# A change to a kernel

A Trainium2 kernel in raw Bass. Each change is traced through the code before it is run; then its result is given, and at the end why.

## The inputs

From the reference program:

~~~python
kernel_name = 'mk_cond_resid_d1_seqx_r2_7f8ea8'
_drawn_inputs = setup_inputs
def setup_inputs(seed: int=0):
    np.random.seed(seed)
    _w = jnp.asarray
    def _rec_inputs():
        import jax
        import jax.numpy as jnp
        _rk = jax.random.key(seed)
        x = -5.722e-05 + 0.9998 * jax.random.normal(jax.random.fold_in(_rk, 1), (2, 2048, 512), jnp.float32)
        _lenS = 2048 - jax.random.randint(jax.random.fold_in(_rk, 7), (2,), 0, max(1, 2048 // 4) + 1, jnp.int32)
        _lenS2 = 2048 - jax.random.randint(jax.random.fold_in(_rk, 8), (2,), 0, max(1, 2048 // 4) + 1, jnp.int32)
        cond_1024 = -0.0142567 + 1.00875 * jax.random.normal(jax.random.fold_in(_rk, 11), (2, 512), jnp.float32)
        return (x, cond_1024)
    x, cond_1024 = _rec_inputs()
    def _L0_cond_setup():
        import jax, jax.numpy as jnp
        import numpy as np
        MODEL_DIM = 512
        NUM_HEADS = 16
        HEAD_DIM = MODEL_DIM // NUM_HEADS
        BATCH = 16
        KEY_LEN = 2048
        key = jax.random.key(seed)
        ks = jax.random.split(key, 10)
        u = lambda k, shape: jax.random.uniform(k, shape, jnp.float32, -0.5, 0.5)
        return {'hidden_states': jax.random.normal(ks[0], (BATCH, 1, MODEL_DIM), jnp.float32), 'key_value_states': jax.random.normal(ks[1], (BATCH, KEY_LEN, MODEL_DIM), jnp.float32), 'Wq': u(ks[2], (MODEL_DIM, MODEL_DIM)), 'bq': u(ks[3], (MODEL_DIM,)), 'Wk': u(ks[4], (MODEL_DIM, MODEL_DIM)), 'bk': u(ks[5], (MODEL_DIM,)), 'Wv': u(ks[6], (MODEL_DIM, MODEL_DIM)), 'bv': u(ks[7], (MODEL_DIM,)), 'Wo': u(ks[8], (MODEL_DIM, MODEL_DIM)), 'bo': u(ks[9], (MODEL_DIM,))}
    _L0_cond_all = _L0_cond_setup()
    _L0_cond_in = {k: v for k, v in _L0_cond_all.items() if k in ('Wq', 'bq', 'Wk', 'bk', 'Wv', 'bv', 'Wo', 'bo')}
    del _L0_cond_all
    return {'x': x, 'cond_1024': cond_1024, 'L0_cond_Wq': _L0_cond_in['Wq'], 'L0_cond_bq': _L0_cond_in['bq'], 'L0_cond_Wk': _L0_cond_in['Wk'], 'L0_cond_bk': _L0_cond_in['bk'], 'L0_cond_Wv': _L0_cond_in['Wv'], 'L0_cond_bv': _L0_cond_in['bv'], 'L0_cond_Wo': _L0_cond_in['Wo'], 'L0_cond_bo': _L0_cond_in['bo']}
def setup_inputs(seed=0):
    import zlib
    import numpy as np
    out = dict(_drawn_inputs(seed))
    spreads = {}
    factors = {'L0_cond_bo': 5.945}
    for name, (base, spread) in spreads.items():
        noise = np.random.default_rng([zlib.crc32(name.encode()), seed]).standard_normal(out[name].shape)
        drawn = base * np.exp(spread * noise) if base else spread * noise
        out[name] = jnp.asarray(drawn.astype(out[name].dtype))
    for name, factor in factors.items():
        out[name] = (out[name] * factor).astype(out[name].dtype)
    return out
~~~

## The kernel

This version passes the check below.

~~~python
from contextlib import ExitStack
import numpy as np
import concourse.bass as bass
from concourse import mybir
P = 128
BATCH = 2
LEN = 2048
D = 512
HEADS = 16
HEAD_DIM = D // HEADS
KT = D // P
MT = D // P
NT = D // P
ROWS = 512
PER_BATCH = LEN // ROWS
CHUNKS = BATCH * PER_BATCH
REP = P // HEADS
CHUNK = KT * ROWS
WARM_UP = 9
SCALE = float(HEAD_DIM) ** -0.5
ROW_HI, ROW_LO, ROW_SMALL = 0, HEADS, 2 * HEADS
C_SELECT = 0
C_SAME = C_SELECT + P
C_HEAD = C_SAME + P
C_LO = C_HEAD + HEADS
C_FOLD = C_LO + 1
C_PAIR = C_FOLD + BATCH * HEADS
C_ALL = C_PAIR + BATCH
F32 = mybir.dt.float32
F32R = mybir.dt.float32r
ALU = mybir.AluOpType
ACT = mybir.ActivationFunctionType
def build(nc, x_t, wv_t, wo_t, wq_t, wk_t, cond_t, columns, constants, out_t):
    with ExitStack() as ctx:
        def sb(name, shape, dtype=F32):
            return ctx.enter_context(nc.sbuf_tensor(name, shape, dtype))
        def sem(name):
            return ctx.enter_context(nc.semaphore(name))
        x_all = sb("x_all", [P, CHUNKS * CHUNK])
        def staged(chunk):
            return x_all[:, chunk * CHUNK:(chunk + 1) * CHUNK].rearrange("p (t n) -> p t n", t=KT)
        wv_raw, wo_raw, wk_raw, wq_raw = (staged(c) for c in (4, 5, 6, 7))
        x_hi = sb("x_hi", [P, BATCH, KT, ROWS], F32R)
        x_lo = sb("x_lo", [P, BATCH, KT, ROWS], F32R)
        wv_hi = sb("wv_hi", [P, KT, D], F32R)
        wv_lo = sb("wv_lo", [P, KT, D], F32R)
        wo_hi = sb("wo_hi", [P, MT, D], F32R)
        wo_lo = sb("wo_lo", [P, MT, D], F32R)
        a_for_hi = sb("a_for_hi", [P, BATCH, KT, P], F32R)
        a_for_lo = sb("a_for_lo", [P, BATCH, KT, P], F32R)
        select = sb("select", [P, P], F32R)
        score_hi = sb("score_hi", [P, ROWS], F32R)
        score_parts = sb("score_parts", [P, ROWS], F32R)
        relu = sb("relu", [P, ROWS])
        attn = sb("attn", [P, ROWS])
        context = sb("context", [P, MT, ROWS])
        ctx_hi = sb("ctx_hi", [P, BATCH, MT, ROWS], F32R)
        ctx_lo = sb("ctx_lo", [P, BATCH, MT, ROWS], F32R)
        wq_hi, wq_lo = ctx_hi[:, 0, :, :], ctx_lo[:, 0, :, :]
        wk_hi, wk_lo = ctx_hi[:, 1, :, :], ctx_lo[:, 1, :, :]
        cond = sb("cond", [P, KT, BATCH])
        cond_parts = sb("cond_parts", [P, KT, P], F32R)
        q_rows = sb("q_rows", [P, D])
        warm = context[:, 0, :].bitcast(mybir.dt.bfloat16)
        cols = sb("cols", [P, 4, MT])
        const = sb("const", [P, C_ALL])
        q_sum = sb("q_sum", [P, MT, BATCH])
        q_heads = sb("q_heads", [P, MT, BATCH * HEADS])
        q_parts = sb("q_parts", [P, MT, P], F32R)
        a_rows = sb("a_rows", [P, D])
        bk_q = sb("bk_q", [P, MT, BATCH])
        c_score = sb("c_score", [P, BATCH])
        bq, bk, bv, bo = (cols[:, n, :] for n in range(4))
        def bank(name):
            return ctx.enter_context(nc.psum_tensor(name, [P, 512], F32))
        v_bank = [bank(f"v_bank{m}") for m in range(MT)]
        o_bank = [bank(f"o_bank{n}") for n in range(2)]
        score_bank = [bank(f"score_bank{b}") for b in range(BATCH)]
        a_psum = o_bank[1][:, 0:KT * BATCH * HEADS].rearrange("p (k n) -> p k n", k=KT)
        q_rows_psum, a_rows_psum = score_bank
        q_psum = o_bank[0][:, 64:64 + MT * BATCH].rearrange("p (m b) -> p m b", m=MT)
        c_psum = o_bank[0][:, 0:MT * BATCH].rearrange("p (m b) -> p m b", m=MT)
        wv_loaded = [sem(f"wv_loaded{k}") for k in range(KT)]
        x0_loaded = [sem(f"x0_loaded{k}") for k in range(KT)]
        small_loaded = sem("small_loaded")
        wq_loaded = [sem(f"wq_loaded{k}") for k in range(KT)]
        wk_loaded = [sem(f"wk_loaded{m}") for m in range(MT)]
        wo_loaded = sem("wo_loaded")
        x_loaded = sem("x_loaded")
        stored = sem("stored")
        wv_hi_ready, wv_lo_ready = sem("wv_hi_ready"), sem("wv_lo_ready")
        wo_hi_ready, wo_lo_ready = sem("wo_hi_ready"), sem("wo_lo_ready")
        warm_ready = sem("warm_ready")
        wk_hi_ready, wk_lo_ready = sem("wk_hi_ready"), sem("wk_lo_ready")
        wq_hi_ready, wq_lo_ready = sem("wq_hi_ready"), sem("wq_lo_ready")
        cond_hi_ready, cond_ready = sem("cond_hi_ready"), sem("cond_ready")
        q_rows_done, q_rows_ready, q_done = sem("q_rows_done"), sem("q_rows_ready"), sem("q_done")
        q_hi_ready, q_parts_ready = sem("q_hi_ready"), sem("q_parts_ready")
        a_rows_done, a_rows_ready = sem("a_rows_done"), sem("a_rows_ready")
        q_sum_ready, q_ready = sem("q_sum_ready"), sem("q_ready")
        a_done, c_done = sem("a_done"), sem("c_done")
        zeros_ready, a_hi_ready, a_ready = sem("zeros_ready"), sem("a_hi_ready"), sem("a_ready")
        c_ready, select_ready = sem("c_ready"), sem("select_ready")
        x0_hi_ready = sem("x0_hi_ready")
        x0_lo_ready = sem("x0_lo_ready")
        x_hi_ready = sem("x_hi_ready")
        x_lo_ready = sem("x_lo_ready")
        score_done, score_hi_ready, score_parts_ready = sem("score_done"), sem("score_hi_ready"), sem("score_parts_ready")
        spread_done, relu_ready, attn_ready = sem("spread_done"), sem("relu_ready"), sem("attn_ready")
        v_done, context_ready = sem("v_done"), sem("context_ready")
        ctx_hi_ready, ctx_lo_ready = sem("ctx_hi_ready"), sem("ctx_lo_ready")
        o_done, out_ready = sem("o_done"), sem("out_ready")
        def wait(eng, semaphore, count):
            if not isinstance(count, int) or count > 0:
                eng.wait_ge(semaphore, count)
        def x_chunk(c, first=0, tiles=KT):
            return x_all[:, bass.ds(c * CHUNK + first * ROWS, tiles * ROWS)]
        block = ctx.enter_context(nc.Block())
        @block.sync
        def _(sp):
            def x0_and_wv(k):
                sp.dma_start(x_chunk(0, k, 1), x_t[0, :, k * ROWS:(k + 1) * ROWS]).then_inc(x0_loaded[k], 16)
                sp.dma_start(wv_raw[:, k, :], wv_t[:, k, :]).then_inc(wv_loaded[k], 16)
            x0_and_wv(0)
            x0_and_wv(1)
            for to, of in ((cond[:, :, :], cond_t), (cols[:, :, :], columns), (const[:, :], constants)):
                sp.dma_start(to, of).then_inc(small_loaded, 16)
            for k in range(KT):
                sp.dma_start(wq_raw[:, k, :], wq_t[:, k, :]).then_inc(wq_loaded[k], 16)
            x0_and_wv(2)
            for m in range(MT):
                sp.dma_start(wk_raw[:, m, :], wk_t[:, m, :]).then_inc(wk_loaded[m], 16)
            x0_and_wv(3)
            sp.dma_start(x_chunk(1), x_t[1]).then_inc(x_loaded, 16)
            sp.dma_start(wo_raw, wo_t).then_inc(wo_loaded, 16)
            sp.wait_ge(wv_lo_ready, KT)
            sp.wait_ge(wo_lo_ready, MT)
            sp.wait_ge(wk_lo_ready, MT)
            with sp.Fori(2, CHUNKS) as c:
                sp.wait_ge(x_loaded, 16 * c - 16)
                sp.dma_start(x_chunk(c), x_t[bass.ds(c, 1)].rearrange("a p n -> (a p) n")).then_inc(x_loaded, 16)
            with sp.Fori(0, CHUNKS - 1) as c:
                sp.wait_ge(out_ready, NT * c + NT)
                sp.dma_start(out_t[bass.ds(c, 1)].rearrange("a p n -> (a p) n"), x_chunk(c)).then_inc(stored, 16)
            for n in range(NT):
                sp.wait_ge(out_ready, NT * (CHUNKS - 1) + n + 1)
                sp.dma_start(out_t[CHUNKS - 1, :, n * ROWS:(n + 1) * ROWS], x_chunk(CHUNKS - 1, n, 1)).then_inc(stored, 16)
            sp.wait_ge(stored, 16 * (CHUNKS - 1 + NT))
        @block.tensor
        def _(pe):
            def product(out, w_hi, w_lo, y_hi, y_lo, first, last):
                pe.matmul(out, w_hi, y_hi, start=first, stop=False)
                pe.matmul(out, w_hi, y_lo, start=False, stop=False)
                return pe.matmul(out, w_lo, y_hi, start=False, stop=last)
            def value_tile(b, m, k):
                at = slice(m * P, (m + 1) * P)
                return product(v_bank[m][:, :], wv_hi[:, k, at], wv_lo[:, k, at],
                               x_hi[:, b, k, :], x_lo[:, b, k, :], k == 0, k == KT - 1)
            def scores(c, b):
                wait(pe, x_lo_ready, KT * c)
                wait(pe, relu_ready, c - 1)
                bank = score_bank[b][:, :]
                for k in range(KT):
                    pe.matmul(bank, a_for_hi[:, b, k, :], x_hi[:, b, k, :], start=k == 0, stop=False)
                    mm = pe.matmul(bank, a_for_lo[:, b, k, :], x_lo[:, b, k, :], start=False, stop=k == KT - 1)
                mm.then_inc(score_done, 1)
            def values(c, b, m):
                wait(pe, context_ready, MT * (c - 1) + m + 1)
                for k in range(KT):
                    mm = value_tile(b, m, k)
                mm.then_inc(v_done, 1)
            def spread(c, b):
                wait(pe, score_parts_ready, c + 1)
                pe.matmul(score_bank[b][:, :], select[:, :], score_parts[:, :], start=True, stop=True).then_inc(spread_done, 1)
            def outputs(c, b):
                if isinstance(c, int) and c == 0:
                    pe.wait_ge(wo_lo_ready, MT)
                wait(pe, ctx_lo_ready, MT * c + MT)
                for n in range(NT):
                    wait(pe, out_ready, NT * c + n - 1)
                    at = slice(n * P, (n + 1) * P)
                    for m in range(MT):
                        mm = product(o_bank[n % 2][:, :], wo_hi[:, m, at], wo_lo[:, m, at],
                                     ctx_hi[:, b, m, :], ctx_lo[:, b, m, :], m == 0, m == MT - 1)
                    mm.then_inc(o_done, 1)
            def step(c, b):
                if not isinstance(c, int) or c > 1:
                    scores(c, b)
                values(c, b, 0)
                spread(c, b)
                for m in range(1, MT):
                    values(c, b, m)
                outputs(c - 1, 1 - b)
            def first_values(k, kinds=range(3)):
                for kind in kinds:
                    w, y = ((wv_hi, x_hi), (wv_hi, x_lo), (wv_lo, x_hi))[kind]
                    for part in ((x0_hi_ready, wv_hi_ready), (x0_lo_ready,), (wv_lo_ready,))[kind]:
                        pe.wait_ge(part, k + 1)
                    for m in range(MT):
                        last = k == KT - 1 and kind == 2
                        mm = pe.matmul(v_bank[m][:, :], w[:, k, m * P:(m + 1) * P], y[:, 0, k, :],
                                       start=k == 0 and kind == 0, stop=last)
                        if last:
                            mm.then_inc(v_done, 1)
            def rows(out, vectors, w_hi, w_lo, hi_ready, lo_ready):
                pe.wait_ge(hi_ready, KT)
                for k in range(KT):
                    pe.matmul(out[:, :], vectors[:, k, :], w_hi[:, k, :], start=k == 0, stop=False)
                pe.wait_ge(lo_ready, KT)
                for k in range(KT):
                    mm = pe.matmul(out[:, :], vectors[:, k, :], w_lo[:, k, :], start=False, stop=k == KT - 1)
                return mm
            pe.wait_ge(warm_ready, 1)
            for _ in range(WARM_UP):
                pe.matmul(o_bank[1][:, :], warm[:, 0:P], warm[:, 0:ROWS], start=True, stop=True)
            first_values(0)
            first_values(1)
            pe.wait_ge(cond_ready, 1)
            rows(q_rows_psum, cond_parts, wq_hi, wq_lo, wq_hi_ready, wq_lo_ready).then_inc(q_rows_done, 1)
            first_values(2, (0, 1))
            pe.wait_ge(q_rows_ready, 1)
            for m in range(MT):
                mm = pe.matmul(q_psum[:, m, :], q_rows[:, m * P:(m + 1) * P], const[:, C_PAIR:C_PAIR + BATCH],
                               start=True, stop=True)
            mm.then_inc(q_done, 1)
            first_values(2, (2,))
            pe.wait_ge(q_parts_ready, 1)
            rows(a_rows_psum, q_parts, wk_hi, wk_lo, wk_hi_ready, wk_lo_ready).then_inc(a_rows_done, 1)
            first_values(3, (0,))
            pe.wait_ge(a_rows_ready, 1)
            for k in range(KT):
                mm = pe.matmul(a_psum[:, k, :], a_rows[:, k * P:(k + 1) * P], const[:, C_FOLD:C_FOLD + BATCH * HEADS],
                               start=True, stop=True)
            mm.then_inc(a_done, 1)
            pe.matmul(c_psum, const[:, C_SAME:C_SAME + P], bk_q[:, :, :], start=True, stop=True).then_inc(c_done, 1)
            first_values(3, (1, 2))
            pe.wait_ge(a_ready, 3 * BATCH)
            scores(0, 0)
            scores(1, 1)
            pe.wait_ge(select_ready, 1)
            spread(0, 0)
            pe.wait_ge(c_ready, 1)
            step(1, 1)
            with pe.Fori(0, PER_BATCH - 1) as i:
                for b in range(BATCH):
                    step(2 * i + 2 + b, b)
            outputs(CHUNKS - 1, 1)
        @block.scalar
        def _(act):
            def first_hi(k):
                act.wait_ge(x0_loaded[k], 16)
                nc.scalar.copy(x_hi[:, 0, k, :], x_chunk(0, k, 1)).then_inc(x0_hi_ready, 1)
                act.wait_ge(wv_loaded[k], 16)
                nc.scalar.copy(wv_hi[:, k, :], wv_raw[:, k, :]).then_inc(wv_hi_ready, 1)
            first_hi(0)
            first_hi(1)
            for k in range(KT):
                act.wait_ge(wq_loaded[k], 16)
                nc.scalar.copy(wq_hi[:, k, :], wq_raw[:, k, :]).then_inc(wq_hi_ready, 1)
            first_hi(2)
            act.wait_ge(q_rows_done, 1)
            nc.scalar.copy(q_rows[:, :], q_rows_psum[:, :]).then_inc(q_rows_ready, 1)
            for m in range(MT):
                act.wait_ge(wk_loaded[m], 16)
                nc.scalar.copy(wk_hi[:, m, :], wk_raw[:, m, :]).then_inc(wk_hi_ready, 1)
            first_hi(3)
            act.wait_ge(a_rows_done, 1)
            nc.scalar.copy(a_rows[:, :], a_rows_psum[:, :]).then_inc(a_rows_ready, 1)
            def hi_of_x(c, b):
                act.wait_ge(x_loaded, 16 * c)
                wait(act, v_done, MT * (c - 1))
                nc.scalar.copy(x_hi[:, b, :, :].rearrange("p k n -> p (k n)"), x_chunk(c)).then_inc(x_hi_ready, 1)
            def round_scores(c, b):
                wait(act, score_done, c + 1)
                wait(act, score_parts_ready, c)
                nc.scalar.copy(score_hi[:, :], score_bank[b][:, :]).then_inc(score_hi_ready, 1)
            def relu_scores(c, b):
                wait(act, spread_done, c + 1)
                wait(act, attn_ready, c)
                nc.scalar.activation(relu[:, :], score_bank[b][:, :], ACT.Relu, bias=c_score[:, b:b + 1]).then_inc(relu_ready, 1)
            def hi_of_context(c, b, m):
                wait(act, context_ready, MT * c + m + 1)
                if m == 0:
                    wait(act, o_done, NT * (c - 1))
                nc.scalar.copy(ctx_hi[:, b, m, :], context[:, m, :]).then_inc(ctx_hi_ready, 1)
            hi_of_x(1, 1)
            round_scores(0, 0)
            act.wait_ge(c_ready, 1)
            relu_scores(0, 0)
            hi_of_context(0, 0, 0)
            round_scores(1, 1)
            for m in range(1, MT):
                hi_of_context(0, 0, m)
            act.wait_ge(wo_loaded, 16)
            for m in range(MT):
                nc.scalar.copy(wo_hi[:, m, :], wo_raw[:, m, :]).then_inc(wo_hi_ready, 1)
            relu_scores(1, 1)
            for m in range(MT):
                hi_of_context(1, 1, m)
            with act.Fori(0, PER_BATCH - 1) as i:
                for b in range(BATCH):
                    c = 2 * i + 2 + b
                    hi_of_x(c, b)
                    round_scores(c, b)
                    relu_scores(c, b)
                    for m in range(MT):
                        hi_of_context(c, b, m)
        @block.gpsimd
        def _(pool):
            nc.gpsimd.memset(a_for_hi[:, :, :, :].bitcast(F32), 0.0).then_inc(zeros_ready, 1)
            nc.gpsimd.memset(a_for_lo[:, :, :, :].bitcast(F32), 0.0).then_inc(zeros_ready, 1)
            nc.gpsimd.memset(cond_parts[:, :, :].bitcast(F32), 0.0).then_inc(zeros_ready, 1)
            nc.gpsimd.memset(q_parts[:, :, :].bitcast(F32), 0.0).then_inc(zeros_ready, 1)
            pool.wait_ge(small_loaded, 48)
            nc.gpsimd.tensor_copy(select[:, :], const[:, C_SELECT:C_SELECT + P]).then_inc(select_ready, 1)
        @block.vector
        def _(dve):
            def lo_part(to, of, hi):
                return nc.vector.tensor_tensor(to, of, hi.bitcast(F32), ALU.subtract)
            def first_lo(k):
                dve.wait_ge(x0_hi_ready, k + 1)
                lo_part(x_lo[:, 0, k, :], x_chunk(0, k, 1), x_hi[:, 0, k, :]).then_inc(x0_lo_ready, 1)
                dve.wait_ge(wv_hi_ready, k + 1)
                lo_part(wv_lo[:, k, :], wv_raw[:, k, :], wv_hi[:, k, :]).then_inc(wv_lo_ready, 1)
            nc.vector.memset(context[:, 0, :], 0.0).then_inc(warm_ready, 1)
            first_lo(0)
            first_lo(1)
            dve.wait_ge(small_loaded, 48)
            dve.wait_ge(zeros_ready, 4)
            nc.vector.tensor_copy(cond_parts[:, :, 0:BATCH], cond[:, :, :]).then_inc(cond_hi_ready, 1)
            dve.wait_ge(cond_hi_ready, 1)
            lo_part(cond_parts[:, :, BATCH:2 * BATCH], cond[:, :, :], cond_parts[:, :, 0:BATCH]).then_inc(cond_ready, 1)
            for k in range(KT):
                dve.wait_ge(wq_hi_ready, k + 1)
                lo_part(wq_lo[:, k, :], wq_raw[:, k, :], wq_hi[:, k, :]).then_inc(wq_lo_ready, 1)
            first_lo(2)
            dve.wait_ge(q_done, 1)
            nc.vector.tensor_tensor(q_sum[:, :, :], q_psum, bq.unsqueeze(2).to_broadcast([P, MT, BATCH]),
                                    ALU.add).then_inc(q_sum_ready, 1)
            dve.wait_ge(q_sum_ready, 1)
            nc.vector.scalar_tensor_tensor(
                out=q_heads[:, :, :].rearrange("p m (b h) -> p (m b) h", b=BATCH),
                in0=q_sum[:, :, :].rearrange("p m b -> p (m b)").unsqueeze(2).to_broadcast([P, MT * BATCH, HEADS]),
                scalar=SCALE, in1=const[:, C_HEAD:C_HEAD + HEADS].unsqueeze(1).to_broadcast([P, MT * BATCH, HEADS]),
                op0=ALU.mult, op1=ALU.mult).then_inc(q_ready, 1)
            dve.wait_ge(q_ready, 1)
            nc.vector.tensor_copy(q_parts[:, :, 0:BATCH * HEADS], q_heads[:, :, :]).then_inc(q_hi_ready, 1)
            dve.wait_ge(q_hi_ready, 1)
            lo_part(q_parts[:, :, BATCH * HEADS:2 * BATCH * HEADS], q_heads[:, :, :],
                    q_parts[:, :, 0:BATCH * HEADS]).then_inc(q_parts_ready, 1)
            nc.vector.scalar_tensor_tensor(
                out=bk_q[:, :, :], in0=q_sum[:, :, :], scalar=SCALE,
                in1=bk.unsqueeze(2).to_broadcast([P, MT, BATCH]), op0=ALU.mult, op1=ALU.mult).then_inc(q_ready, 1)
            for m in range(MT):
                dve.wait_ge(wk_hi_ready, m + 1)
                lo_part(wk_lo[:, m, :], wk_raw[:, m, :], wk_hi[:, m, :]).then_inc(wk_lo_ready, 1)
            first_lo(3)
            dve.wait_ge(a_done, 1)
            a_by_batch = a_psum.rearrange("p k (b h) -> p k b h", b=BATCH)
            for b in range(BATCH):
                twice = a_by_batch[:, :, b, :].unsqueeze(2).to_broadcast([P, KT, 2, HEADS])
                for to in (a_for_hi, a_for_lo):
                    nc.vector.tensor_copy(to[:, b, :, ROW_HI:ROW_LO + HEADS].rearrange("p k (s h) -> p k s h", s=2),
                                          twice).then_inc(a_ready, 1)
                dve.wait_ge(a_ready, 3 * b + 1)
                lo_part(a_for_hi[:, b, :, ROW_SMALL:ROW_SMALL + HEADS], a_by_batch[:, :, b, :],
                        a_for_hi[:, b, :, ROW_HI:ROW_HI + HEADS]).then_inc(a_ready, 1)
            dve.wait_ge(c_done, 1)
            nc.vector.tensor_reduce(c_score[:, :], c_psum.rearrange("p m b -> p b m"), mybir.AxisListType.X,
                                    ALU.add).then_inc(c_ready, 1)
            def split_scores(c, b):
                wait(dve, score_hi_ready, c + 1)
                wait(dve, spread_done, c)
                nc.vector.scalar_tensor_tensor(
                    out=score_parts[:, :], in0=score_hi[:, :].bitcast(F32), scalar=const[:, C_LO:C_LO + 1],
                    in1=score_bank[b][:, :], op0=ALU.mult, op1=ALU.add).then_inc(score_parts_ready, 1)
            def lo_of_context(c, b, m):
                wait(dve, ctx_hi_ready, MT * c + m + 1)
                lo_part(ctx_lo[:, b, m, :], context[:, m, :], ctx_hi[:, b, m, :]).then_inc(ctx_lo_ready, 1)
            def clip_scores(c):
                wait(dve, relu_ready, c + 1)
                nc.vector.tensor_scalar(attn[:, :], relu[:, :], 1.0, None, ALU.min).then_inc(attn_ready, 1)
                wait(dve, attn_ready, c + 1)
            def context_tile(c, b, m):
                wait(dve, v_done, MT * c + m + 1)
                nc.vector.scalar_tensor_tensor(
                    out=context[:, m, :], in0=v_bank[m][:, :], scalar=bv[:, m:m + 1], in1=attn[:, :],
                    op0=ALU.add, op1=ALU.mult).then_inc(context_ready, 1)
                if m >= 1:
                    lo_of_context(c, b, m - 1)
                if m == MT - 1:
                    lo_of_context(c, b, m)
            def step(c, b):
                split_scores(c, b)
                clip_scores(c)
                for m in range(MT):
                    context_tile(c, b, m)
            def add_output(c, n):
                wait(dve, o_done, NT * c + n + 1)
                x_tile = x_chunk(c, n, 1)
                nc.vector.scalar_tensor_tensor(
                    out=x_tile, in0=o_bank[n % 2][:, :], scalar=bo[:, n:n + 1], in1=x_tile,
                    op0=ALU.add, op1=ALU.add).then_inc(out_ready, 1)
            def lo_of_x(c, b, first, tiles):
                wait(dve, x_hi_ready, c)
                lo_part(x_lo[:, b, first:first + tiles, :], x_chunk(c, first, tiles),
                        x_hi[:, b, first:first + tiles, :]).then_inc(x_lo_ready, tiles)
            lo_of_x(1, 1, 0, KT)
            split_scores(0, 0)
            clip_scores(0)
            context_tile(0, 0, 0)
            context_tile(0, 0, 1)
            split_scores(1, 1)
            context_tile(0, 0, 2)
            context_tile(0, 0, 3)
            for m in range(MT):
                dve.wait_ge(wo_hi_ready, m + 1)
                lo_part(wo_lo[:, m, :], wo_raw[:, m, :], wo_hi[:, m, :]).then_inc(wo_lo_ready, 1)
            clip_scores(1)
            for m in range(MT):
                context_tile(1, 1, m)
            with dve.Fori(0, PER_BATCH - 1) as i:
                for b in range(BATCH):
                    c = 2 * i + 2 + b
                    add_output(c - 2, 0)
                    lo_of_x(c, b, 0, KT // 2)
                    add_output(c - 2, 1)
                    lo_of_x(c, b, KT // 2, KT // 2)
                    for n in range(2, NT):
                        add_output(c - 2, n)
                    step(c, b)
            for c in (CHUNKS - 2, CHUNKS - 1):
                for n in range(NT):
                    add_output(c, n)
def constant_columns():
    const = np.zeros((P, C_ALL), np.float32)
    p = np.arange(P)
    head = p // REP
    for first in (ROW_HI, ROW_LO, ROW_SMALL):
        const[first:first + HEADS, C_SELECT:C_SELECT + P] = np.arange(HEADS)[:, None] == head[None, :]
    const[:, C_SAME:C_SAME + P] = head[:, None] == head[None, :]
    const[:, C_HEAD:C_HEAD + HEADS] = head[:, None] == np.arange(HEADS)[None, :]
    const[ROW_LO:ROW_LO + HEADS, C_LO] = -1.0
    for first in (0, BATCH * HEADS):
        const[first:first + BATCH * HEADS, C_FOLD:C_FOLD + BATCH * HEADS] = np.eye(BATCH * HEADS)
    for first in (0, BATCH):
        const[first:first + BATCH, C_PAIR:C_PAIR + BATCH] = np.eye(BATCH)
    return const
def by_value_tile(w):
    w = w.reshape(HEADS, MT, REP, *w.shape[1:])
    return np.moveaxis(w, 1, 2).reshape(P, MT, *w.shape[3:])
def kernel(x, cond_1024, L0_cond_Wq, L0_cond_bq, L0_cond_Wk, L0_cond_bk, L0_cond_Wv, L0_cond_bv, L0_cond_Wo,
           L0_cond_bo):
    import concourse.bacc as bacc
    from concourse.bass_utils import run_bass_kernel_spmd
    x, cond, Wq, bq, Wk, bk, Wv, bv, Wo, bo = (
        np.asarray(a) for a in (x, cond_1024, L0_cond_Wq, L0_cond_bq, L0_cond_Wk, L0_cond_bk, L0_cond_Wv,
                                L0_cond_bv, L0_cond_Wo, L0_cond_bo))
    def in_by_out(w):
        w = by_value_tile(w).reshape(P, MT, KT, P)
        return w.transpose(3, 2, 1, 0).reshape(P, KT, D)
    laid = {
        "x_t": x.reshape(BATCH, PER_BATCH, ROWS, KT, P).transpose(1, 0, 4, 3, 2).reshape(CHUNKS, P, CHUNK),
        "wv_t": in_by_out(Wv),
        "wo_t": by_value_tile(Wo.T),
        "wq_t": in_by_out(Wq),
        "wk_t": by_value_tile(Wk),
        "cond_t": cond.reshape(BATCH, KT, P).transpose(2, 1, 0),
        "columns": np.stack([by_value_tile(bq), by_value_tile(bk), by_value_tile(bv), bo.reshape(NT, P).T], axis=1),
        "constants": constant_columns(),
    }
    laid = {name: np.ascontiguousarray(a) for name, a in laid.items()}
    nc = bacc.Bacc("TRN2", target_bir_lowering=False, num_devices=1)
    ins = [nc.dram_tensor(name, a.shape, mybir.dt.from_np(a.dtype), kind="ExternalInput").ap()
           for name, a in laid.items()]
    out = nc.dram_tensor("out_t", (CHUNKS, P, CHUNK), F32, kind="ExternalOutput").ap()
    build(nc, *ins, out)
    r = run_bass_kernel_spmd(nc, [laid], core_ids=[0])
    out = r.results[0]["out_t"].reshape(PER_BATCH, BATCH, P, NT, ROWS)
    return out.transpose(1, 0, 4, 3, 2).reshape(BATCH, LEN, D)
~~~

## The check

Each version is built for the chip and then run in the instruction-level simulator with its race detector on. The run must end, and the outputs must be finite and agree with the reference within bounds. A version can fail by a data race, a semaphore race, a deadlock, NaN or inf, wrong values, a read of memory that it has not written, or a refusal by the build. The simulator fills memory that was never written with NaN and refuses most reads of bytes that still belong to an earlier tile.

## Change 1, to the kernel above

~~~diff
--- before.py
+++ after.py
@@ -142,10 +142,15 @@
             with sp.Fori(0, CHUNKS - 1) as c:
                 sp.wait_ge(out_ready, NT * c + NT)
                 sp.dma_start(out_t[bass.ds(c, 1)].rearrange("a p n -> (a p) n"), x_chunk(c)).then_inc(stored, 16)
-            for n in range(NT):
+            for n in range(NT - 1):
                 sp.wait_ge(out_ready, NT * (CHUNKS - 1) + n + 1)
                 sp.dma_start(out_t[CHUNKS - 1, :, n * ROWS:(n + 1) * ROWS], x_chunk(CHUNKS - 1, n, 1)).then_inc(stored, 16)
-            sp.wait_ge(stored, 16 * (CHUNKS - 1 + NT))
+            for half in range(2):
+                sp.wait_ge(out_ready, NT * CHUNKS + half)
+                at = (NT - 1) * ROWS + half * ROWS // 2
+                sp.dma_start(out_t[CHUNKS - 1, :, at:at + ROWS // 2],
+                             x_all[:, bass.ds((CHUNKS - 1) * CHUNK + at, ROWS // 2)]).then_inc(stored, 16)
+            sp.wait_ge(stored, 16 * (CHUNKS + NT))
         @block.tensor
         def _(pe):
             def product(out, w_hi, w_lo, y_hi, y_lo, first, last):
@@ -172,11 +177,11 @@
             def spread(c, b):
                 wait(pe, score_parts_ready, c + 1)
                 pe.matmul(score_bank[b][:, :], select[:, :], score_parts[:, :], start=True, stop=True).then_inc(spread_done, 1)
-            def outputs(c, b):
+            def outputs(c, b, tiles=NT):
                 if isinstance(c, int) and c == 0:
                     pe.wait_ge(wo_lo_ready, MT)
                 wait(pe, ctx_lo_ready, MT * c + MT)
-                for n in range(NT):
+                for n in range(tiles):
                     wait(pe, out_ready, NT * c + n - 1)
                     at = slice(n * P, (n + 1) * P)
                     for m in range(MT):
@@ -232,19 +237,28 @@
                 mm = pe.matmul(a_psum[:, k, :], a_rows[:, k * P:(k + 1) * P], const[:, C_FOLD:C_FOLD + BATCH * HEADS],
                                start=True, stop=True)
             mm.then_inc(a_done, 1)
+            pe.wait_ge(q_ready, 2)
             pe.matmul(c_psum, const[:, C_SAME:C_SAME + P], bk_q[:, :, :], start=True, stop=True).then_inc(c_done, 1)
-            first_values(3, (1, 2))
+            first_values(3, (1,))
             pe.wait_ge(a_ready, 3 * BATCH)
             scores(0, 0)
             scores(1, 1)
             pe.wait_ge(select_ready, 1)
             spread(0, 0)
+            first_values(3, (2,))
             pe.wait_ge(c_ready, 1)
             step(1, 1)
             with pe.Fori(0, PER_BATCH - 1) as i:
                 for b in range(BATCH):
                     step(2 * i + 2 + b, b)
-            outputs(CHUNKS - 1, 1)
+            outputs(CHUNKS - 1, 1, NT - 1)
+            for half in range(2):
+                pe.wait_ge(out_ready, NT * CHUNKS - 2 - (1 - half))
+                at, cols_at = slice((NT - 1) * P, D), slice(half * ROWS // 2, (half + 1) * ROWS // 2)
+                for m in range(MT):
+                    mm = product(o_bank[1 - half][:, 0:ROWS // 2], wo_hi[:, m, at], wo_lo[:, m, at],
+                                 ctx_hi[:, 1, m, cols_at], ctx_lo[:, 1, m, cols_at], m == 0, m == MT - 1)
+                mm.then_inc(o_done, 1)
         @block.scalar
         def _(act):
             def first_hi(k):
@@ -258,11 +272,11 @@
                 act.wait_ge(wq_loaded[k], 16)
                 nc.scalar.copy(wq_hi[:, k, :], wq_raw[:, k, :]).then_inc(wq_hi_ready, 1)
             first_hi(2)
+            for m in range(MT):
+                act.wait_ge(wk_loaded[m], 16)
+                nc.scalar.copy(wk_hi[:, m, :], wk_raw[:, m, :]).then_inc(wk_hi_ready, 1)
             act.wait_ge(q_rows_done, 1)
             nc.scalar.copy(q_rows[:, :], q_rows_psum[:, :]).then_inc(q_rows_ready, 1)
-            for m in range(MT):
-                act.wait_ge(wk_loaded[m], 16)
-                nc.scalar.copy(wk_hi[:, m, :], wk_raw[:, m, :]).then_inc(wk_hi_ready, 1)
             first_hi(3)
             act.wait_ge(a_rows_done, 1)
             nc.scalar.copy(a_rows[:, :], a_rows_psum[:, :]).then_inc(a_rows_ready, 1)
@@ -334,6 +348,9 @@
                 dve.wait_ge(wq_hi_ready, k + 1)
                 lo_part(wq_lo[:, k, :], wq_raw[:, k, :], wq_hi[:, k, :]).then_inc(wq_lo_ready, 1)
             first_lo(2)
+            for m in range(MT):
+                dve.wait_ge(wk_hi_ready, m + 1)
+                lo_part(wk_lo[:, m, :], wk_raw[:, m, :], wk_hi[:, m, :]).then_inc(wk_lo_ready, 1)
             dve.wait_ge(q_done, 1)
             nc.vector.tensor_tensor(q_sum[:, :, :], q_psum, bq.unsqueeze(2).to_broadcast([P, MT, BATCH]),
                                     ALU.add).then_inc(q_sum_ready, 1)
@@ -351,9 +368,6 @@
             nc.vector.scalar_tensor_tensor(
                 out=bk_q[:, :, :], in0=q_sum[:, :, :], scalar=SCALE,
                 in1=bk.unsqueeze(2).to_broadcast([P, MT, BATCH]), op0=ALU.mult, op1=ALU.mult).then_inc(q_ready, 1)
-            for m in range(MT):
-                dve.wait_ge(wk_hi_ready, m + 1)
-                lo_part(wk_lo[:, m, :], wk_raw[:, m, :], wk_hi[:, m, :]).then_inc(wk_lo_ready, 1)
             first_lo(3)
             dve.wait_ge(a_done, 1)
             a_by_batch = a_psum.rearrange("p k (b h) -> p k b h", b=BATCH)
@@ -429,9 +443,16 @@
                     for n in range(2, NT):
                         add_output(c - 2, n)
                     step(c, b)
-            for c in (CHUNKS - 2, CHUNKS - 1):
-                for n in range(NT):
-                    add_output(c, n)
+            for n in range(NT):
+                add_output(CHUNKS - 2, n)
+            for n in range(NT - 1):
+                add_output(CHUNKS - 1, n)
+            for half in range(2):
+                dve.wait_ge(o_done, NT * CHUNKS + half)
+                x_half = x_all[:, bass.ds(CHUNKS * CHUNK - ROWS + half * ROWS // 2, ROWS // 2)]
+                nc.vector.scalar_tensor_tensor(
+                    out=x_half, in0=o_bank[1 - half][:, 0:ROWS // 2], scalar=bo[:, NT - 1:NT], in1=x_half,
+                    op0=ALU.add, op1=ALU.add).then_inc(out_ready, 1)
 def constant_columns():
     const = np.zeros((P, C_ALL), np.float32)
     p = np.arange(P)
~~~

### Trace

1. The diff, hunk by hunk.
   - SP tail: three full tile stores, then two 256-column stores of tile 3 of chunk 7; the final `stored` count becomes `16 * (CHUNKS + NT)`.
   - `outputs` gains `tiles=NT`.
   - PE start: a new `pe.wait_ge(q_ready, 2)` precedes the `c_psum` matmul, and kind 2 of `first_values(3)` moves behind `spread(0, 0)`.
   - PE tail: `outputs(7, 1, 3)`, then two half-width groups into `o_bank[1 - half]`, gated by `out_ready`.
   - ACT: the `wk_hi` copies move before the `q_rows` copy.
   - DVE: the `wk_lo` subtractions move before the `q_done` wait.
   - DVE tail: chunk 7 gets three full adds, then two half adds from `o_bank[1 - half]`.

2. SP tail.
   - `out_ready` gets 4 per chunk for chunks 0 to 6, which is 28. Chunk 7 then gives 29, 30, 31 for n = 0, 1, 2, and 32, 33 for the halves.
   - SP waits 29, 30, 31, then `NT * CHUNKS + half` = 32 and 33. Each store follows its own add.
   - `at` is 1536, then 1536 + 512 // 2 = 1792, each 256 wide, ending at 2048 = CHUNK. The SBUF side is `7 * 2048 + at`, the same columns.
   - There are 7 + 3 + 2 = 12 stores, and 16 * 12 = 192 equals `16 * (8 + 4)`. This closes.

3. `q_ready` wait. The increments are one from `q_heads` and one from `bk_q`.
   - Before the change, `wk_lo` came after `bk_q` on DVE and PE waited on `wk_lo_ready`. With `wk_lo` moved ahead, that no longer covers `bk_q`.
   - The new wait for 2 needs both increments, so `bk_q` is written before the `c_psum` matmul reads it.
   - DVE's own `wait_ge(q_ready, 1)` precedes the issue of the second increment, so only `q_heads` can meet it.
   - DVE reaches `bk_q` without needing `a_done` or `c_done`, so no cycle arises.

4. Moved `wk_hi` and `wk_lo`. Can the new order block?
   - ACT runs `first_hi(2)`, then four copies gated by `wk_loaded[m]`, which are unconditional loads on SP, then waits `q_rows_done`. PE reaches that from the `wq` parts alone, and those come earlier on ACT and DVE.
   - DVE's `wk_lo` needs only `wk_hi_ready`. PE later waits `q_done`'s chain through `q_rows_ready`, which ACT supplies. No loop.
   - Does the reload of chunk 7 over `wq_raw` stay behind the `wq_lo` reads? SP waits `wv_lo_ready` 4, whose last increment is in `first_lo(3)`, after DVE's `q_done` wait. `q_done` follows PE's `wq_lo_ready` wait in `rows`. The chain holds.
   - `wk_hi` and `wk_lo` occupy `ctx_hi[:, 1]` and `ctx_lo[:, 1]`. Their next writers are `hi_of_context(1, 1, m)` on ACT, after its `a_rows_done` wait, and `lo_of_context(1, 1, m)` on DVE, after `a_done`. Both follow PE's reads of `wk`.

5. Kind 2 of `first_values(3)` after `spread(0, 0)`.
   - The groups in the four `v_bank`s stay open while PE writes `score_bank[0]` and `score_bank[1]`. The Trainium skill's PSUM page confines a start flag's clearing to the bank it writes, so the open sums survive.
   - `scores(0, 0)` reads `x_lo[:, 0]`, covered by `x0_lo_ready` 4 in kind 1. `scores(1, 1)` waits `x_lo_ready` 4, from ACT's `hi_of_x(1, 1)` (its `v_done` wait is 0) and DVE's `lo_of_x(1, 1)`.
   - `spread(0, 0)` needs `score_parts_ready` 1, which DVE gives before any `v_done` wait. `context_tile(0, 0, 0)` is the first to wait `v_done`, and PE gives it right after the spread, with `wv_lo_ready` 4 already due from `first_lo(3)`.
   - `x_hi[:, 0]` is next overwritten by `hi_of_x(2, 0)`, which waits `v_done` 4, now after kind 2 and the scores. MATMULs complete in program order, so that count also covers the earlier reads. This closes.

6. `outputs(7, 1, 3)`, n = 0, 1, 2.
   - The waits are `out_ready` 4 * 7 + n - 1 = 27, 28, 29, on banks 0, 1, 0.
   - Bank 0 was last read by add (6, 2), count 27. Bank 1 was last read by (6, 3), count 28. Bank 0 again was last read by (7, 0), count 29. Each wait is exactly the count of the reader that must finish.

7. PE half 0. The lines are `pe.wait_ge(out_ready, NT * CHUNKS - 2 - (1 - half))` and output `o_bank[1 - half][:, 0:ROWS // 2]`.
   - With half = 0 the wait is 32 - 2 - 1 = 29 and the bank is `o_bank[1]`.
   - The previous contents of `o_bank[1]` are tile n = 1 of chunk 7. Its reader is `add_output(7, 1)`, `in0=o_bank[n % 2][:, :]`, which raises `out_ready` from 29 to 30.
   - So 29 proves only that `add_output(7, 0)` is finished. The unsplit n = 3 would have waited 4 * 7 + 3 - 1 = 30.
   - Could another wait cover the missing count? After the n = 2 wait of 29, PE executes only the n = 2 matmuls and this wait, already satisfied. `ctx_lo_ready` 32 predates the chunk's output adds. DVE's `o_done` wait of 30 orders the read after PE's n = 1 write, not before PE's next write.
   - Nothing therefore orders DVE's read of `o_bank[1]` before the half 0 matmuls that start with `m == 0`.

8. PE half 1. The wait is 32 - 2 - 0 = 30 and the bank is `o_bank[0]`.
   - Its last content is n = 2, read by `add_output(7, 2)`, which raises the count to 31.
   - 30 proves only `add_output(7, 1)`. The n = 2 read of `o_bank[0]` is likewise unordered against the half 1 write. Both waits are one short.

9. Does timing hide it? Between n = 1 and half 0, PE runs the 12 matmuls of n = 2, while DVE has one 512-element add to make. Usually the read would end first, and the values could come out right.
   - That is a matter of speed, not of a semaphore. The PSUM page says a TensorE write beside a VectorE read in one bank and quadrant is a collision, with no arbitration, and asks for a semaphore guard per bank. The check's race detector looks for exactly such an unordered pair.

10. DVE tail. The waits are `o_done` 32 and 33. PE's count is 28 + 3 = 31 after n = 2, then 32 and 33.
    - `x_half` starts at 8 * 2048 - 512 = 15872 and then 16128, disjoint and matching SP's stores.
    - `bo[:, NT - 1:NT]` is `[P, 1]` and there is one PSUM tensor input, which is legal. The half matmuls write 256 fp32 columns within one bank. These close.

11. Weighing. The reordered start holds, with the new `q_ready` wait replacing the order lost by moving `wk_lo`. The tail's counts for stores and `o_done` agree. The fault is the pair of `out_ready` waits on PE, 29 and 30 where the banks' readers reach 30 and 31. The first met is the half 0 write of `o_bank[1]` against `add_output(7, 1)`, then half 1 on `o_bank[0]`. Both lack any ordering on every schedule, while wrong values are unlikely. The forecast is a data race on PSUM.

Verdict before the run: it fails with a data race (chance of passing: 4 in 100).

### Result

The version failed with a data race.

~~~text
PsumBankConflict: PSUM bank conflict (core 0): DVE READ(o_bank1) and the earlier PE WRITE(o_bank1) both use PSUM bank 5, partitions 0-31, and nothing orders them: the earlier instruction is PE instruction #869 and engine DVE is only synchronized with PE instructions through #850.
Prior Instruction I-695 :  PE Matmult out=[dt.float32@o_bank1_set:[[512, 128], [1, 256]]] in=[dt.float32r@ctx_hi_set+3072:[[4096, 128], [1, 256]], dt.float32r@wo_hi_set+1408:[[2048, 128], [1, 128]]] start_tensor_calc=False stop_tensor_calc=False tile_size=(128, 128) tile_position=(0, 0) 
Current Instruction I-1206 : DVE TensorScalarPtr wait:S[o_done]>=30 out=[dt.float32@x_all_set+14848:[[16384, 128], [1, 512]]] in=[dt.float32@o_bank1_set:[[512, 128], [1, 512]], dt.float32@cols_set+13:[[16, 128], [1, 1]], dt.float32@x_all_set+14848:[[16384, 128], [1, 512]]] op0=AluOpType.add reverse0=False op1=AluOpType.add reverse1=False apply_transpose=False is_tensor_scalar_addr=False is_scalar_tensor_tensor=True is_tensor_tensor_scan=False negate_second_output=False  update:S[out_ready]++1
~~~

## Trying a fix

Steps 7 and 8 already found this fault. PE #869, a half-width matmul on o_bank1, waits only for out_ready 29, while the DVE read waiting o_done 30 at x_all 14848 is tile 1 of chunk 7, which raises out_ready to 30. Half 1 is likewise one short.

~~~diff
--- before.py
+++ after.py
@@ -254,5 +254,5 @@
             outputs(CHUNKS - 1, 1, NT - 1)
             for half in range(2):
-                pe.wait_ge(out_ready, NT * CHUNKS - 2 - (1 - half))
+                pe.wait_ge(out_ready, NT * CHUNKS - 2 + half)
                 at, cols_at = slice((NT - 1) * P, D), slice(half * ROWS // 2, (half + 1) * ROWS // 2)
                 for m in range(MT):
~~~

The waits become 30 and 31, the counts raised by add_output(7, 1) on o_bank[1] and add_output(7, 2) on o_bank[0], so both reads end before the half writes. Those adds need o_done 30 and 31, which PE gives before the respective waits, so no cycle arises. The store counts are untouched. The remaining risk is a fault in the reordered start or the tail that this conflict hid, though the traced chains there close. Chance of passing: 95 in 100.

The patched version passed the check.

The patched version passed, so the check finds no fault in the reordered start, the late kind 2 or the tail; it was not run on a chip. The patch cures the fault: 30 and 31 are the counts of the banks' last readers, so no more order is added than needed, and both halves of the change stay. The wait of half 1 was mended in the same line, and no run tested it alone.

## Why change 1 failed

The rule comes from the Trainium skill's PSUM page: a TensorE write and a VectorE read in one bank and quadrant need a semaphore guard. Before the change, `outputs` met it for tile 3 with `NT * c + n - 1`, the count of the tile two back in the same bank. On a chip (not run) harm depends on when the add reads: it may finish during the twelve n = 2 matmuls, but nothing keeps the half 0 write from meeting it or coming before it.

The trace in hindsight. The forecast was right, and by the real cause: step 7 decided it. Step 4 is false in "PE reaches that from the `wq` parts alone": before `q_rows_done`, PE also waits `warm_ready`, `cond_ready` and the x and wv parts of `first_values(0)` and `first_values(1)`. These are supplied earlier too, so its conclusion stands. Step 8's second fault is absent from the patched version, which waits 31; the message did not reach it. The pass settles for the check the doubts on the moved `wk` parts, the `q_ready` wait and the late kind 2. Step 9's guess that the read would usually end first is settled by no run: the message calls the PE write the earlier instruction, and nothing was run on a chip.

To carry over. When a loop's tail is split and its PSUM banks are swapped, check for every half that the write is ordered after the bank's last reader, by a wait for the count which that reader raises or through another wait, rather than carrying over a shifted formula.
